# A change to a kernel

A Trainium2 kernel in Tile for eight cores. Each change is traced through the code before it is run; then its result is given, and at the end why.

## The inputs

From the reference program:

~~~python
kernel_name = 'mk_seq_postln_d1_jaxref_r8_668b85'
~~~

The reference program's inputs, by name, type and shape, before any split over the cores:

~~~text
L0_attn_x: bfloat16 [1, 2048, 128]
L0_attn_q_proj_weight: bfloat16 [128, 128]
L0_attn_k_proj_weight: bfloat16 [128, 128]
L0_attn_v_proj_weight: bfloat16 [128, 128]
L0_attn_o_proj_weight: bfloat16 [128, 128]
L0_ffn_ln1_w: bfloat16 [128]
L0_ffn_ln1_b: bfloat16 [128]
L0_ffn_w_qkv: bfloat16 [128, 384]
L0_ffn_w_proj: bfloat16 [128, 128]
L0_ffn_ln2_w: bfloat16 [128]
L0_ffn_ln2_b: bfloat16 [128]
L0_ffn_gate_w: bfloat16 [128, 8]
L0_ffn_gate_b: bfloat16 [8]
L0_ffn_w1: bfloat16 [8, 128, 512]
L0_ffn_w2: bfloat16 [8, 512, 128]
~~~

## The kernel

This version passes the check below.

~~~python
import numpy as np
import ml_dtypes
from concourse import mybir
import concourse.bass as bass
AF = mybir.ActivationFunctionType
ALU = mybir.AluOpType
F32 = mybir.dt.float32
F16 = mybir.dt.float16
BF = mybir.dt.bfloat16
U32 = mybir.dt.uint32
G8 = [list(range(8))]
SCALE = float(1.0 / np.sqrt(8.0))
EPS = 1e-5
SHIFT2 = 40.0
def input_shard_spec():
    return {}
def _tables():
    inv = 1.0 / 10000.0 ** (np.arange(0, 8, 2, dtype=np.float32) / 8)
    ang = np.arange(2048, dtype=np.float32)[:, None] * inv.astype(np.float32)
    cos, sin = np.cos(ang), np.sin(ang)
    p = np.arange(128)
    d = p % 8
    C = cos[:, d // 2].T
    S = sin[:, d // 2].T * np.where(d % 2 == 0, -1.0, 1.0)[:, None]
    CS = np.stack([C, S], 1).reshape(128, 2, 16, 16, 8)
    CS = np.ascontiguousarray(CS.transpose(2, 0, 1, 4, 3)).reshape(4, 4, 128, 2, 128)
    CS = np.ascontiguousarray(CS.transpose(0, 2, 3, 1, 4)).reshape(4, 128, 2, 512).astype(np.float16)
    hm = (p[:, None] // 8 == np.arange(16)[None, :]).astype(np.float32)
    r, pp = p[:, None] // 16, p[:, None] % 16
    ii = np.arange(16)[None, :]
    dm = np.stack([np.where(8 * pp + r <= 8 * ii + c, 3e38, 0.0) for c in range(8)], 1)
    kk = np.arange(128)[None, :]
    cau = (128 * np.arange(8)[:, None] + 8 * (kk % 16) + kk // 16)[None] - 8 * p[:, None, None]
    ipm = np.zeros((128, 256), np.float32)
    ipm[p, p] = 1.0
    ipm[p, 128 + (p ^ 1)] = 1.0
    return CS, hm, dm.astype(ml_dtypes.bfloat16), ipm.astype(ml_dtypes.bfloat16), cau.astype(np.float16)
def kernel(tc, ins, outs):
    nc = tc.nc
    CS, hm, dm, ipm, cau = _tables()
    d_cs = nc.inline_tensor(CS, name="tab_cs")
    d_hm = nc.inline_tensor(hm, name="tab_hm")
    d_dm = nc.inline_tensor(np.ascontiguousarray(dm), name="tab_dm")
    d_id = nc.inline_tensor(np.eye(128, dtype=np.float32), name="tab_id")
    d_ip = nc.inline_tensor(ipm, name="tab_ip")
    d_cau = nc.inline_tensor(np.ascontiguousarray(cau), name="tab_cau")
    d_io = nc.inline_tensor(np.tile(np.arange(8, dtype=np.float32), (128, 1)), name="tab_iota")
    LO, HI = float(2.0 ** -120), float(2.0 ** 100)
    x = ins["L0_attn_x"]
    out = outs[0]
    with (
        tc.sbuf_pool(name="const", bufs=1) as cp,
        tc.sbuf_pool(name="pp", bufs=6) as ppool,
        tc.sbuf_pool(name="wk", bufs=2) as wk,
        tc.psum_pool(name="sc", bufs=2) as scp,
        tc.psum_pool(name="acc", bufs=1) as accp,
        tc.psum_pool(name="ms", bufs=2) as msp,
    ):
        head = tc.manual_schedule(engines={mybir.EngineType.PE, mybir.EngineType.Activation, mybir.EngineType.DVE})
        head.__enter__()
        pid = nc.vector.partition_id()
        xn = cp.tile([128, 2, 1024], BF, name="xn")
        xv = x[0].rearrange("(t p r) d -> p t (r d)", t=2, p=128, r=8)
        wq = cp.tile([128, 4, 128], BF, name="wq")
        ip = cp.tile([128, 256], BF, name="ip")
        idf = cp.tile([128, 128], F32, name="idf")
        cs = cp.tile([128, 2, 2048], F16, name="cs")
        hmt = cp.tile([128, 16], F32, name="hmt")
        dma = cp.tile([128, 8, 16], BF, name="dma")
        iot = cp.tile([128, 8], F32, name="iot")
        idb = ip[:, 0:128]
        def wld(eng, n, k):
            eng.dma_start(out=wq[:, n, :], in_=ins[f"L0_attn_{k}_proj_weight"][:, :])
        nc.sync.dma_start(out=xn[:, 0, :], in_=xv[:, 0, :])
        nc.scalar.dma_start(out=ip[:], in_=d_ip[:])
        wld(nc.sync, 1, "k")
        nc.scalar.dma_start(out=hmt[:], in_=d_hm[:])
        wld(nc.sync, 0, "q")
        nc.sync.dma_start(out=cs[:, :, 0:512], in_=d_cs[:][0])
        nc.sync.dma_start(out=cs[:, :, 512:1024], in_=d_cs[:][1])
        wld(nc.sync, 2, "v")
        nc.sync.dma_start(out=xn[:, 1, :], in_=xv[:, 1, :])
        nc.sync.dma_start(out=dma[:], in_=d_dm[:])
        nc.sync.dma_start(out=cs[:, :, 1024:1536], in_=d_cs[:][2])
        nc.sync.dma_start(out=cs[:, :, 1536:2048], in_=d_cs[:][3])
        wld(nc.sync, 3, "o")
        nc.sync.dma_start(out=idf[:], in_=d_id[:])
        wqkv = cp.tile([128, 384], BF, name="wqkv")
        nc.sync.dma_start(out=wqkv[:], in_=ins["L0_ffn_w_qkv"][:, :])
        wpr = cp.tile([128, 128], BF, name="wpr")
        nc.sync.dma_start(out=wpr[:], in_=ins["L0_ffn_w_proj"][:, :])
        lnb = cp.tile([128, 4], BF, name="lnb")
        for n, k in enumerate(("ln1_w", "ln1_b", "ln2_w", "ln2_b")):
            nc.sync.dma_start(out=lnb[:, n:n + 1], in_=ins[f"L0_ffn_{k}"][:].rearrange("(p o) -> p o", o=1))
        gwb = cp.tile([128, 8], BF, name="gwb")
        nc.sync.dma_start(out=gwb[:], in_=ins["L0_ffn_gate_w"][:, :])
        gbb = cp.tile([1, 8], BF, name="gbb")
        nc.sync.dma_start(out=gbb[:], in_=ins["L0_ffn_gate_b"][:].rearrange("(o e) -> o e", o=1))
        nc.sync.dma_start(out=iot[:], in_=d_io[:])
        w1 = cp.tile([128, 8, 512], BF, name="w1")
        nc.sync.dma_start(out=w1[:], in_=ins["L0_ffn_w1"][:, :, :].rearrange("e d h -> d e h"))
        w2 = cp.tile([128, 4, 8, 128], BF, name="w2")
        for c in range(4):
            nc.sync.dma_start(out=w2[:, c, :, :], in_=ins["L0_ffn_w2"][:, 128 * c:128 * c + 128, :].rearrange("e p d -> p e d"))
        mh = cp.tile([128, 2], F32, name="mh")
        nc.vector.memset(mh[:], -0.5)
        one1 = cp.tile([1, 128], F32, name="one1")
        nc.vector.memset(one1[:], 1.0)
        v1 = cp.tile([128, 16, 16, 9], F16, name="v1")
        nc.gpsimd.memset(v1[:, :, :, 8:9], 1.0)
        dP = [cp.tile([128, 16, 128], BF, name=f"dP{k}") for k in range(8)]
        for k in range(1, 8):
            nc.gpsimd.memset(dP[k][:, :, 0:16 * k], 0.0)
        pays = []
        for t in range(2):
            pay = cp.tile([128, 272], F16, name=f"pay{t}")
            nc.gpsimd.memset(pay[:, 128:272].rearrange("p (h e) -> p h e", e=9)[:, :, 8:9], 1.0)
            pays.append(pay)
        rxs = [cp.tile([128, 8, 272], F16, name=f"rx{t}") for t in range(2)]
        ros = [cp.tile([128, 8, 128], BF, name=f"ro{t}") for t in range(2)]
        recs = cp.tile([128, 4, 16], F32, name="recs")
        xT = cp.tile([128, 2, 8, 8, 16], BF, name="xT")
        xTf = xT[:].rearrange("p t k r q -> p (t k r q)")
        k1 = cp.tile([128, 2048], F16, name="k1")
        wT = cp.tile([128, 6, 128], BF, name="wT")
        qbd1 = cp.tile([128, 2, 16, 128], F16, name="qbd1")
        qbd2 = cp.tile([128, 2, 16, 128], F16, name="qbd2")
        hmx = cp.tile([128, 16, 128], F16, name="hmx")
        dmt = cp.tile([128, 16], BF, name="dmt")
        xoT = cp.tile([128, 2, 128], BF, name="xoT")
        WQ, WQS, WK, WKS, WV, WO = range(6)
        def tr_w(specs, cpy=None, pool=msp, tag="ms"):
            ps = pool.tile([128, 2, 128], BF, name="ps_w", tag=tag)
            for n, (src, sw, dst) in enumerate(specs):
                nc.tensor.transpose(ps[:, n, :], wq[:, src, :], ip[:, 128 * sw:128 * sw + 128])
            d0 = specs[0][2]
            (cpy or nc.vector.tensor_copy)(wT[:, d0:d0 + len(specs), :], ps[:, 0:len(specs), :])
        def half_x(t, hf, cpy):
            ps = msp.tile([128, 4, 128], BF, name="ps_x", tag="ms")
            for r in range(4):
                nc.tensor.transpose(ps[:, r, :], xn[:, t, 512 * hf + 128 * r:512 * hf + 128 * r + 128], idb)
            cpy(xT[:, t, :, 4 * hf:4 * hf + 4, :].rearrange("p k r q -> p r k q"), ps[:].rearrange("p r (k q) -> p r k q", q=16))
        def kmm(kb0, nb, pool, tag):
            n = 128 * nb
            ps = pool.tile([128, 2, 256], F32, name="ps_k", tag=tag)
            for w in range(2):
                nc.tensor.matmul(ps[:, w, 0:n], wT[:, (WK, WKS)[w], :], xTf[:, 128 * kb0:128 * kb0 + n], start=True, stop=True)
            return ps
        def kmul(kb0, nb, ps):
            n = 128 * nb
            t1 = wk.tile([128, 2, 256], F16, name="rt1", tag="rt1", bufs=3)
            nc.vector.tensor_tensor(t1[:, :, 0:n], ps[:, :, 0:n], cs[:, :, 128 * kb0:128 * kb0 + n], op=ALU.mult)
            return t1
        def kadd(kb0, nb, t1, eng):
            n = 128 * nb
            eng.tensor_tensor(k1[:, 128 * kb0:128 * kb0 + n], t1[:, 0, 0:n], t1[:, 1, 0:n], op=ALU.add)
        def kpart(kb0, nb, pool, tag, add=None):
            kadd(kb0, nb, kmul(kb0, nb, kmm(kb0, nb, pool, tag)), add or nc.vector)
        def chunk_v(ch, cpy=None):
            ps = msp.tile([128, 4, 128], F32, name="ps_v", tag="ms")
            for b in range(4):
                o = 512 * ch + 128 * b
                nc.tensor.matmul(ps[:, b, :], xTf[:, o:o + 128], wT[:, WV, :], start=True, stop=True)
            (cpy or nc.vector.tensor_copy)(v1[:, 4 * ch:4 * ch + 4, :, 0:8], ps[:].rearrange("p b (h e) -> p b h e", e=8))
        def bd(dst, src, h0=0, h1=16, eng=None):
            (eng or nc.vector).tensor_tensor(dst[:, h0:h1, :], hmx[:, h0:h1, :], src.unsqueeze(1).to_broadcast([128, h1 - h0, 128]), op=ALU.mult)
        def q_x(t):
            nc.vector.tensor_copy(xoT[:, t, :].rearrange("p (k q) -> p k q", q=16), xT[:, t, :, bass.ds(pid, 1), :].rearrange("p k o q -> p k (o q)"))
        def q_mm(t):
            ps = msp.tile([128, 2, 128], F32, name="ps_q", tag="ms")
            for w in range(2):
                nc.tensor.matmul(ps[:, w, :], wT[:, (WQ, WQS)[w], :], xoT[:, t, :], start=True, stop=True)
            return ps
        def q_mul(t, ps):
            tq = cs[:, :, 1024 * t:1024 * t + 1024].rearrange("p w (k r q) -> p w k r q", k=8, r=8)
            t1 = wk.tile([128, 2, 128], F16, name="qt", tag="qt")
            nc.vector.tensor_tensor(t1[:].rearrange("p w (k q) -> p w k q", q=16), ps[:].rearrange("p w (k q) -> p w k q", q=16), tq[:, :, :, bass.ds(pid, 1), :].rearrange("p w k o q -> p w k (o q)"), op=ALU.mult)
            return t1
        def q_add(t1):
            q1 = wk.tile([128, 128], F16, name="q1", tag="q1")
            nc.vector.tensor_tensor(q1[:], t1[:, 0, :], t1[:, 1, :], op=ALU.add)
            return q1
        pend = []
        def flush(k=0):
            while len(pend) > k:
                pend.pop(0)()
        LAG = 2
        def group(qbd, t, acc, subs, bias=0.0, nm=None):
            ps = scp.tile([128, 2, 512], F32, name="ps_s", tag="sc")
            off = 0
            pvs = []
            for kT, vfn, h0, nh, first, last, i0, diag in subs:
                n = 128 - i0
                hb = nh // 2
                w = hb * n
                for b in range(2):
                    o = ps[:, b, off:off + w]
                    hs = slice(h0 + b * hb, h0 + (b + 1) * hb)
                    if nm is not None:
                        nc.tensor.matmul(o, one16[:], nm[:, hs, i0:128], start=True, stop=False)
                    if nm is not None and diag:
                        nc.tensor.matmul(o, idb, dmn[:, 0:hb, 0:n], start=False, stop=False)
                    nc.tensor.matmul(o, kT, qbd[:, t, hs, i0:128], start=nm is None, stop=True)
                if diag:
                    P = dP[i0 // 16][:, h0:h0 + nh, :]
                else:
                    P = ppool.tile([128, 8, 128], BF, name="P", tag="P")
                pvs.append((P, off, w, subs[len(pvs)]))
                off += w
            for P, o, w, (kT, vfn, h0, nh, first, last, i0, diag) in pvs:
                hb = nh // 2
                nc.scalar.activation(P[:, 0:nh, i0:128].rearrange("p (b j) n -> p b j n", b=2), ps[:, :, o:o + w].rearrange("p b (j n) -> p b j n", j=hb), AF.Exp, scale=SCALE, bias=bias)
                if diag:
                    pv = P[:, 0:nh, i0:i0 + 16]
                    nc.vector.tensor_tensor(pv, pv, dmt[:].unsqueeze(1).to_broadcast([128, nh, 16]), op=ALU.min)
            def do_pv():
                for P, o, w, (kT, vfn, h0, nh, first, last, i0, diag) in pvs:
                    for j in range(nh):
                        nc.tensor.matmul(acc[:, h0 + j, :], P[:, j, :], vfn(h0 + j), start=first and h0 + j == 0, stop=last, skip_group_check=True)
            pend.append(do_pv)
            flush(LAG)
        def rstd(src, dst):
            nc.gpsimd.tensor_tensor(dst, src, mh[:, 0:src.shape[1]], op=ALU.pow)
        def ln_stats(y):
            st = wk.tile([128, 6], F32, name="st", tag="st")
            nc.vector.bn_stats(st[:], y)
            mv = wk.tile([128, 2], F32, name="mv", tag="mv")
            nc.vector.bn_aggr(mv[:], st[:])
            return mv
        x1s = [cp.tile([128, 128], F32, name=f"x1_{t}") for t in range(2)]
        def normalise(acc, ri):
            rec = recs[:, ri, :]
            nc.vector.reciprocal(rec, acc[:, :, 8])
            att = wk.tile([128, 16, 8], F16, name="att", tag="att")
            nc.vector.tensor_tensor(att[:], acc[:, :, 0:8], rec.unsqueeze(2).to_broadcast([128, 16, 8]), op=ALU.mult)
            return att
        idh = cp.tile([128, 128], F16, name="idh")
        nc.gpsimd.tensor_copy(idh[:], idb[:])
        lnf = cp.tile([128, 4], F32, name="lnf")
        gwf = cp.tile([128, 8], F32, name="gwf")
        gbf = cp.tile([1, 8], F32, name="gbf")
        def proj(att, w, res, name):
            ps = msp.tile([128, 128], F16, name="ps_at", tag="ms")
            nc.tensor.transpose(ps[:], att[:].rearrange("p h e -> p (h e)"), idh[:])
            aT = wk.tile([128, 128], F16, name="aT", tag="aT")
            nc.vector.tensor_copy(aT[:], ps[:])
            yield
            py = msp.tile([128, 128], F32, name="ps_y", tag="ms")
            nc.tensor.matmul(py[:], aT[:], w, start=True, stop=True)
            y = wk.tile([128, 128], F32, name=name, tag=name)
            nc.vector.tensor_tensor(y[:], py[:], res, op=ALU.add)
            yield
            return y
        def fin1(t, acc):
            att = normalise(acc, t)
            yield
            y = yield from proj(att, wT[:, WO, :], xn[:, t, bass.ds(pid * 128, 128)], "y1")
            mv = ln_stats(y[:])
            tt = wk.tile([128, 2], F32, name="tt", tag="tt")
            nc.vector.tensor_scalar(tt[:, 0:1], mv[:, 1:2], EPS, None, op0=ALU.add)
            rt = wk.tile([128, 1], F32, name="rt", tag="rt")
            nc.vector.reciprocal(rt[:], tt[:, 0:1])
            nc.vector.tensor_scalar(tt[:, 1:2], mv[:, 1:2], rt[:], EPS, op0=ALU.mult, op1=ALU.add)
            rr = wk.tile([128, 2], F32, name="rr", tag="rr")
            rstd(tt[:], rr[:])
            yield
            x1 = x1s[t]
            nc.vector.tensor_scalar(x1[:], y[:], mv[:, 0:1], rr[:, 0:1], op0=ALU.subtract, op1=ALU.mult)
            z = wk.tile([128, 128], F32, name="z", tag="z")
            nc.vector.tensor_scalar(z[:], x1[:], rr[:, 1:2], None, op0=ALU.mult)
            yield
            pz = msp.tile([128, 128], F32, name="ps_z", tag="ms")
            nc.tensor.transpose(pz[:], z[:], idf[:])
            xf = wk.tile([128, 128], F32, name="xf", tag="xf")
            nc.vector.tensor_scalar(xf[:], pz[:], lnf[:, 0:1], lnf[:, 1:2], op0=ALU.mult, op1=ALU.add)
            xh = wk.tile([128, 2, 128], F16, name="xh", tag="xh")
            nc.vector.tensor_copy(xh[:, 0, :], xf[:])
            nc.vector.tensor_tensor(xh[:, 1, :], xf[:], xh[:, 0, :], op=ALU.subtract)
            yield
            yield
            pay = pays[t]
            pk = msp.tile([128, 128], F32, name="ps_k2", tag="ms")
            for q in range(2):
                nc.tensor.matmul(pk[:], wqkv[:, 128:256], xh[:, q, :], start=q == 0, stop=q == 1)
            nc.vector.tensor_copy(pay[:, 0:128], pk[:])
            yield
            pv = msp.tile([128, 128], F32, name="ps_v2", tag="ms")
            for q in range(2):
                nc.tensor.matmul(pv[:], xh[:, q, :], wqkv[:, 256:384], start=q == 0, stop=q == 1)
            nc.vector.tensor_copy(pay[:, 128:272].rearrange("p (h e) -> p h e", e=9)[:, :, 0:8], pv[:].rearrange("p (h e) -> p h e", e=8))
            yield
            with tc.collective(replica_groups=G8, shared_outs=[rxs[t][:]], sems=1) as cc:
                (r,) = cc.sems
                cc.remote_dma_broadcast_einops(rxs[t][:], pay[:], remote_sem=r, repeat="R p f -> S p R f")
                cc.wait_inc(r, 16, acquire=[rxs[t][:]])
            pq = msp.tile([128, 128], F32, name="ps_q2", tag="ms")
            for q in range(2):
                nc.tensor.matmul(pq[:], wqkv[:, 0:128], xh[:, q, :], start=q == 0, stop=q == 1)
            q2 = wk.tile([128, 128], F16, name="q2", tag="q2")
            nc.vector.tensor_copy(q2[:], pq[:])
            yield
            bd(qbd2[:, t], q2[:], 0, 8)
            yield
            bd(qbd2[:, t], q2[:], 8, 16)
            yield
        bads = cp.tile([128, 2], F16, name="bads")
        rxb = cp.tile([128, 8, 2], F16, name="rxb")
        ones1 = cp.tile([128, 1], F16, name="ones1")
        nc.gpsimd.memset(ones1[:], 1.0)
        preok = cp.tile([128, 16], F32, name="preok")
        avg = cp.tile([128, 128], F32, name="avg")
        nc.gpsimd.memset(avg[:], 1.0 / 128.0)
        wgc = cp.tile([128, 8], F32, name="wgc")
        gB = cp.tile([128, 8], F32, name="gB")
        iou = cp.tile([128, 8], U32, name="iou")
        def in_range(dst, src, prev):
            nc.vector.scalar_tensor_tensor(dst, src, LO, prev, op0=ALU.is_ge, op1=ALU.mult)
            nc.vector.scalar_tensor_tensor(dst, src, HI, dst, op0=ALU.is_le, op1=ALU.mult)
        def flag_pre():
            nc.vector.memset(preok[:], 1.0)
            for ri in range(3):
                in_range(preok[:], recs[:, ri, :], preok[:])
        def flag_local():
            in_range(preok[:], recs[:, 3, :], preok[:])
            fm = wk.tile([128, 1], F32, name="fm", tag="fm")
            nc.vector.tensor_reduce(fm[:], preok[:], axis=mybir.AxisListType.X, op=ALU.min)
            nc.vector.tensor_scalar(bads[:], fm[:].to_broadcast([128, 2]), -1.0, 1.0, op0=ALU.mult, op1=ALU.add)
        def flag_send():
            with tc.collective(replica_groups=G8, shared_outs=[rxb[:]], sems=1) as cc:
                (r,) = cc.sems
                cc.remote_dma_broadcast_einops(rxb[:], bads[:], remote_sem=r, repeat="R p f -> S p R f")
                cc.wait_inc(r, 16, acquire=[rxb[:]])
        fi = cp.tile([1, 1], mybir.dt.int32, name="fi")
        def flag_value():
            pf = msp.tile([1, 16], F32, name="ps_f", tag="ms")
            nc.tensor.matmul(pf[:], ones1[:], rxb[:].rearrange("p r f -> p (r f)"), start=True, stop=True)
            fs = wk.tile([1, 1], F32, name="fs", tag="fs")
            nc.vector.tensor_reduce(fs[:], pf[:], axis=mybir.AxisListType.X, op=ALU.add)
            nc.vector.tensor_copy(fi[:], fs[:])
        def gate_consts():
            nc.vector.tensor_copy(iou[:], iot[:])
            wg = wk.tile([128, 8], F32, name="wg", tag="wg")
            nc.vector.tensor_scalar(wg[:], gwf[:], lnf[:, 2:3], None, op0=ALU.mult)
            yield
            yield
            pm = msp.tile([128, 2, 8], F32, name="ps_g", tag="ms")
            nc.tensor.matmul(pm[:, 0, :], avg[:], wg[:], start=True, stop=True)
            nc.tensor.matmul(pm[:, 1, :], one1[:], gbf[:], start=True, stop=False)
            nc.tensor.matmul(pm[:, 1, :], lnf[:, 3:4].to_broadcast([128, 128]), gwf[:], start=False, stop=True)
            nc.vector.tensor_tensor(wgc[:], wg[:], pm[:, 0, :], op=ALU.subtract)
            nc.vector.tensor_copy(gB[:], pm[:, 1, :])
            yield
        def rstd1(mv, name):
            r = wk.tile([128, 1], F32, name=name, tag=name)
            nc.vector.tensor_scalar(mv[:, 1:2], mv[:, 1:2], EPS, None, op0=ALU.add)
            nc.gpsimd.tensor_tensor(r[:], mv[:, 1:2], mh[:, 0:1], op=ALU.pow)
            return r
        def send_out(t, cur):
            mv = ln_stats(cur[:])
            rr = rstd1(mv, "rro")
            ob = wk.tile([128, 128], BF, name="ob", tag="ob")
            nc.vector.tensor_scalar(ob[:], cur[:], mv[:, 0:1], rr[:], op0=ALU.subtract, op1=ALU.mult)
            with tc.collective(replica_groups=G8, shared_outs=[ros[t][:]], sems=1) as cc:
                (r,) = cc.sems
                cc.remote_dma_broadcast_einops(ros[t][:], ob[:], remote_sem=r, repeat="R p f -> S p R f")
                cc.wait_inc(r, 16, acquire=[ros[t][:]])
            nc.sync.dma_start(out=out[0].rearrange("(t p r) d -> t p (r d)", t=2, p=128, r=8)[t], in_=ros[t][:].rearrange("p r d -> p (r d)"))
        def gate(t, acc, tail, fill, hook):
            x1 = x1s[t]
            att = normalise(acc, 2 + t)
            if tail:
                hook(0)
            fill(2)
            yield
            ps = msp.tile([128, 128], F16, name="ps_at", tag="ms")
            nc.tensor.transpose(ps[:], att[:].rearrange("p h e -> p (h e)"), idh[:])
            aT = wk.tile([128, 128], F16, name="aT", tag="aT")
            nc.vector.tensor_copy(aT[:], ps[:])
            fill(1)
            yield
            py = msp.tile([128, 128], F32, name="ps_y", tag="ms")
            nc.tensor.matmul(py[:], aT[:], wpr[:], start=True, stop=True)
            x2 = wk.tile([128, 128], F32, name="x2", tag="x2")
            nc.vector.tensor_tensor(x2[:], py[:], x1[:], op=ALU.add)
            fill(1)
            mv = ln_stats(x2[:])
            rr = rstd1(mv, "rr2")
            r0 = wk.tile([128, 128], F32, name="r0", tag="r0")
            nc.gpsimd.tensor_tensor(r0[:], x1[:], x2[:], op=ALU.add)
            if tail:
                hook(1)
            yield
            px = msp.tile([128, 128], F32, name="ps_z", tag="ms")
            nc.tensor.transpose(px[:], x2[:], idf[:])
            xt = wk.tile([128, 128], F32, name="xt2", tag="xt2")
            (nc.scalar.copy if tail else nc.vector.tensor_copy)(xt[:], px[:])
            fill(2)
            yield
            pl = msp.tile([128, 8], F32, name="ps_l", tag="ms")
            nc.tensor.matmul(pl[:], xt[:], wgc[:], start=True, stop=True)
            lg = wk.tile([128, 8], F32, name="lg", tag="lg")
            nc.vector.scalar_tensor_tensor(lg[:], pl[:], rr[:], gB[:], op0=ALU.mult, op1=ALU.add)
            z = wk.tile([128, 128], F16, name="zh", tag="zh")
            nc.vector.tensor_scalar(z[:], x2[:], mv[:, 0:1], rr[:], op0=ALU.subtract, op1=ALU.mult)
            mx = wk.tile([128, 8], F32, name="mx", tag="mx")
            nc.vector.max(mx[:], lg[:])
            ix = wk.tile([128, 8], U32, name="ix", tag="ix")
            nc.vector.max_index(ix[:], mx[:], lg[:])
            ohh = wk.tile([128, 8], F16, name="ohh", tag="ohh")
            nc.vector.tensor_tensor(ohh[:], iou[:], ix[:, 0:1].to_broadcast([128, 8]), op=ALU.is_equal)
            fill(2)
            pz = msp.tile([128, 128], F16, name="ps_zh", tag="ms")
            nc.tensor.transpose(pz[:], z[:], idh[:])
            xh = wk.tile([128, 128], F16, name="xg", tag="xg")
            if tail:
                nc.scalar.activation(xh[:], pz[:], AF.Identity, scale=lnf[:, 2:3], bias=lnf[:, 3:4])
            else:
                nc.vector.tensor_scalar(xh[:], pz[:], lnf[:, 2:3], lnf[:, 3:4], op0=ALU.mult, op1=ALU.add)
            fill(2)
            yield
            if not tail:
                yield
            return r0, ohh, xh
        def mask_x(xm, xh, ohh, e0, n, pool, tag):
            po = pool.tile([128, n, 128], F32, name="ps_oh", tag=tag)
            for e in range(n):
                nc.tensor.matmul(po[:, e, :], ohh[:, e0 + e:e0 + e + 1].to_broadcast([128, 128]), idh[:], start=True, stop=True)
            nc.vector.tensor_tensor(xm[:, e0:e0 + n, :], po[:], xh[:].unsqueeze(1).to_broadcast([128, n, 128]), op=ALU.mult)
        def fin2a(t, acc):
            r0, ohh, xh = yield from gate(t, acc, False, lambda n: None, None)
            xm = wk.tile([128, 8, 128], F16, name="xm", tag="xm")
            for hf in range(2):
                mask_x(xm, xh, ohh, 4 * hf, 4, msp, "ms")
                yield
            flag_pre()
            oh = wk.tile([128, 8], F32, name="oh", tag="oh")
            nc.vector.tensor_scalar(oh[:], ohh[:], 0.5, None, op0=ALU.mult)
            ph = msp.tile([128, 4, 128], F32, name="ps_h", tag="ms")
            for c in range(4):
                for e in range(8):
                    nc.tensor.matmul(ph[:, c, :], w1[:, e, 128 * c:128 * c + 128], xm[:, e, :], start=e == 0, stop=e == 7)
                    if e % 4 == 3:
                        yield
            hT = wk.tile([128, 4, 128], F16, name="hT", tag="hT", bufs=1)
            u = wk.tile([128, 4, 128], F32, name="gu", tag="gu", bufs=1)
            hs = wk.tile([128, 4, 128], F32, name="hs", tag="hs", bufs=1)
            nc.vector.tensor_copy(hs[:], ph[:])
            nc.vector.tensor_tensor(u[:], hs[:], hs[:], op=ALU.mult)
            nc.vector.scalar_tensor_tensor(u[:], u[:], float(1.0 / 0.044715), hs[:], op0=ALU.add, op1=ALU.mult)
            yield
            yield
            nc.scalar.activation(u[:], u[:], AF.Tanh, scale=float(np.sqrt(2 / np.pi) * 0.044715))
            nc.vector.scalar_tensor_tensor(hT[:], u[:], 1.0, hs[:], op0=ALU.add, op1=ALU.mult)
            yield
            yield
            cur = r0
            for hf in range(2):
                py = msp.tile([128, 4, 128], F32, name="ps_y2", tag="ms")
                for c in range(4):
                    nc.tensor.matmul(py[:], hT[:, c, :], w2[:, c, 4 * hf:4 * hf + 4, :], start=c == 0, stop=c == 3)
                    if c < 3:
                        yield
                for e in range(4):
                    nxt = wk.tile([128, 128], F32, name="x3", tag="x3")
                    nc.vector.scalar_tensor_tensor(nxt[:], py[:, e, :], oh[:, 4 * hf + e:4 * hf + e + 1], cur[:], op0=ALU.mult, op1=ALU.add)
                    cur = nxt
                yield
            send_out(t, cur)
            yield
        def fin2b(t, acc, hook):
            jn = [0]
            jk = accp.tile([128, 512], F32, name="junk", tag="aA")
            def fill(n):
                for _ in range(n):
                    nc.tensor.matmul(jk[:], wqkv[:, 0:128], w1[:, jn[0] % 8, :], start=True, stop=True)
                    jn[0] += 1
            nc.scalar.activation(gel[:], mh[:, 0:1], AF.Gelu_apprx_tanh)
            r0, ohh, xh = yield from gate(t, acc, True, fill, hook)
            xm = wk.tile([128, 8, 128], F16, name="xm", tag="xm")
            mask_x(xm, xh, ohh, 0, 2, msp, "ms")
            mask_x(xm, xh, ohh, 2, 2, msp, "ms")
            py = accp.tile([128, 128], F32, name="ps_yb", tag="aB")
            hTs = {}
            def first(p):
                ph = scp.tile([128, 2, 4, 128], F32, name="ps_hb", tag="sc")
                for e in range(2):
                    for c in range(4):
                        nc.tensor.matmul(ph[:, e, c, :], w1[:, 2 * p + e, 128 * c:128 * c + 128], xm[:, 2 * p + e, :], start=True, stop=True)
                hTs[p] = wk.tile([128, 2, 4, 128], F16, name="hTb", tag="hTb")
                nc.scalar.activation(hTs[p][:], ph[:], AF.Gelu_apprx_tanh)
            def second(p):
                for e in range(2):
                    for c in range(4):
                        nc.tensor.matmul(py[:], hTs[p][:, e, c, :], w2[:, c, 2 * p + e, :], start=p + e + c == 0, stop=p == 3 and e == 1 and c == 3)
            first(0)
            mask_x(xm, xh, ohh, 4, 2, msp, "ms")
            first(1)
            mask_x(xm, xh, ohh, 6, 2, msp, "ms")
            second(0)
            first(2)
            second(1)
            first(3)
            second(2)
            if hook:
                hook(2)
            second(3)
            cur = wk.tile([128, 128], F32, name="x3", tag="x3")
            nc.vector.tensor_tensor(cur[:], py[:], r0[:], op=ALU.add)
            yield
            send_out(t, cur)
            yield
        gel = cp.tile([128, 1], F32, name="gel")
        def step(gen, n=1):
            for _ in range(n):
                if gen is not None and next(gen, 1) is None:
                    pass
        def chain(*fs):
            for f in fs:
                f()
                yield
        VC, SC = nc.vector.tensor_copy, nc.scalar.copy
        jsrc = cp.tile([128, 512], BF, name="jsrc")
        nc.vector.memset(jsrc[:], 0.0)
        jkt = accp.tile([128, 512], F32, name="junk0", tag="aB")
        def warm(n):
            for _ in range(n):
                nc.tensor.matmul(jkt[:], jsrc[:, 0:128], jsrc[:], start=True, stop=True)
        warm(6)
        half_x(0, 0, SC)
        tr_w([(1, 0, WK), (1, 1, WKS)], VC, scp, "sc")
        half_x(0, 1, VC)
        tr_w([(0, 0, WQ), (0, 1, WQS)], VC, scp, "sc")
        nc.scalar.copy(hmx[:], hmt[:].unsqueeze(2).to_broadcast([128, 16, 128]))
        kps = kmm(0, 1, scp, "sc")
        q_x(0)
        qps = q_mm(0)
        tr_w([(2, 0, WV)], SC, scp, "sc")
        warm(1)
        t1 = kmul(0, 1, kps)
        t2 = q_mul(0, qps)
        kadd(0, 1, t1, nc.vector)
        q1 = q_add(t2)
        chunk_v(0, SC)
        bd(qbd1[:, 0], q1[:], 0, 4)
        bd(qbd1[:, 0], q1[:], 4, 8)
        half_x(1, 0, SC)
        half_x(1, 1, SC)
        head.__exit__(None, None, None)
        nc.vector.tensor_copy(dmt[:], dma[:, bass.ds(pid, 1), :].rearrange("p o i -> p (o i)"))
        bd(qbd1[:, 0], q1[:], 8, 16)
        accA1 = accp.tile([128, 16, 9], F32, name="accA1", tag="aA")
        accB1 = accp.tile([128, 16, 9], F32, name="accB1", tag="aB")
        def blk(t, kb, h0, nh, lastkb):
            i0 = 16 * (kb - 8 * t) if kb >= 8 * t else 0
            return (k1[:, 128 * kb:128 * kb + 128], lambda h: v1[:, kb, h, :], h0, nh, kb == 0, kb == lastkb, i0, kb >= 8 * t)
        def l1(t, acc, lastkb, *items, nm=None):
            group(qbd1, t, acc, [blk(t, kb, h0, nh, lastkb) for kb, h0, nh in items], nm=nm)
        qh = {}
        def q_t1():
            qh[0] = q_mul(1, q_mm(1))
        def q_t1b():
            qh[1] = q_add(qh[0])
        def late_consts():
            nc.gpsimd.tensor_copy(lnf[:], lnb[:])
            nc.gpsimd.tensor_copy(gwf[:], gwb[:])
            nc.gpsimd.tensor_copy(gbf[:], gbb[:])
        PL = nc.gpsimd
        KP = lambda kb, nb=2, eng=None: (lambda: kpart(kb, nb, msp, "ms", eng))
        def seqf(*fs):
            def go():
                for f in fs:
                    f()
            return go
        bg = chain(seqf(KP(1, 1), lambda: q_x(1)), KP(2), seqf(q_t1, q_t1b),
                   lambda: (bd(qbd1[:, 1], qh[1][:], 0, 8), bd(qbd1[:, 1], qh[1][:], 8, 16, PL)),
                   KP(4), lambda: chunk_v(1), KP(6), lambda: None, lambda: tr_w([(3, 0, WO)]),
                   seqf(KP(8, 1), late_consts), KP(9, 1), lambda: chunk_v(2), KP(10, 1), KP(11, 1), KP(12, 1), KP(13, 1), lambda: chunk_v(3), KP(14, 1), KP(15, 1))
        with tc.manual_schedule(engines={mybir.EngineType.PE, mybir.EngineType.Activation}):
            A = lambda *it: (lambda: l1(0, accA1, 7, *it))
            B = lambda *it: (lambda: l1(1, accB1, 7, *it))
            H = lambda k: [(k, 0, 8), (k, 8, 8)]
            b0, b1, b2, b3, b4, b5, b6, b7 = (H(k) for k in range(8))
            seq = [A(i) for k in range(3) for i in H(k)]
            seq += [B(b0[0]), A((4, 0, 16)), B(b0[1]), A((3, 0, 8), (6, 0, 8)), B(b1[0]), A((3, 8, 8), (6, 8, 8)), B(b1[1]),
                    A((5, 0, 16), (7, 0, 16)), B(b2[0]), B(b2[1]), B(b3[0]), B(b3[1])]
            seq2 = [B(b4[0]), B(b4[1])] + [B(i) for k in (8, 9) for i in H(k)] + [B(b5[0]), B(b5[1])]
            seq2 += [B((10, 0, 8), (15, 0, 8)), B(b6[0]), B((11, 0, 8), (14, 0, 8)), B((12, 0, 16)), B((10, 8, 8), (15, 8, 8)), B(b6[1]),
                     B((13, 0, 16)), B((11, 8, 8), (14, 8, 8)), B(b7[0]), B(b7[1])]
            for g in seq:
                g()
                step(bg)
            f1a = None
            for n, g in enumerate(seq2):
                g()
                step(bg)
                if n >= 2:
                    f1a = f1a or fin1(0, accA1)
                    step(f1a)
            step(f1a, 50)
            accA2 = accp.tile([128, 16, 9], F32, name="accA2", tag="aA")
            def l2(t, src, slot, acc, first, last, nm=None):
                rx = rxs[src]
                vv = rx[:, slot, 128:272].rearrange("p (h e) -> p h e", e=9)
                for h0 in (0, 8):
                    group(qbd2, t, acc, [(rx[:, slot, 0:128], lambda h: vv[:, h, :], h0, 8, first, last, 0, False)], bias=-SHIFT2 if nm is None else 0.0, nm=nm)
                    yield
            f1b = None
            for s in range(8):
                for _ in l2(0, 0, s, accA2, s == 0, False):
                    if f1b is None and s >= 1:
                        f1b = fin1(1, accB1)
                    step(f1b)
            step(f1b, 50)
            gc = gate_consts()
            for s in range(8):
                for _ in l2(0, 1, s, accA2, False, s == 7):
                    step(gc)
            accB2 = accp.tile([128, 16, 9], F32, name="accB2", tag="aB")
            f2a = None
            cnt = 0
            for src in range(2):
                for s in range(8):
                    for _ in l2(1, src, s, accB2, src == 0 and s == 0, src == 1 and s == 7):
                        cnt += 1
                        if cnt == 2:
                            f2a = fin2a(0, accA2)
                        step(f2a)
            flush()
            step(f2a, 50)
            def hook(k):
                (flag_local, flag_send, flag_value)[k]()
            step(fin2b(1, accB2, hook), 60)
        flagv = nc.values_load(fi[0:1, 0:1], min_val=0, max_val=4096)
        with tc.If(flagv > 0):
            one16 = cp.tile([16, 128], F32, name="one16")
            nc.vector.memset(one16[:], 1.0)
            dmn = cp.tile([128, 8, 128], BF, name="dmn")
            nc.gpsimd.memset(dmn[:], 0.0)
            nc.vector.tensor_scalar(dmn[:, :, 0:16], dmt[:].unsqueeze(1).to_broadcast([128, 8, 16]), 1.0, -1e30, op0=ALU.is_lt, op1=ALU.mult)
            cau_t = cp.tile([128, 8, 128], F16, name="cau_t")
            nc.sync.dma_start(out=cau_t[:], in_=d_cau[:])
            cf = cp.tile([128, 1], F32, name="cf")
            nc.vector.tensor_copy(cf[:], iot[:, bass.ds(pid, 1)])
            cmask = cp.tile([128, 8, 128], F32, name="cmask")
            nc.vector.tensor_scalar(cmask[:], cau_t[:], cf[:], -3e38, op0=ALU.is_gt, op1=ALU.mult)
            sm = cp.tile([128, 512], F32, name="sm")
            mxs = cp.tile([128, 16, 4], F32, name="mxs")
            mxm = cp.tile([128, 16], F32, name="mxm")
            nmb = cp.tile([16, 16, 128], F32, name="nmb")
            def rowmax(qbd, t, chunks):
                for h in range(16):
                    for n, (kc, mk) in enumerate(chunks):
                        ps = scp.tile([128, 512], F32, name="ps_m", tag="sc")
                        nc.tensor.matmul(ps[:], qbd[:, t, h, :], kc, start=True, stop=True)
                        src = ps
                        if mk is not None:
                            nc.vector.tensor_tensor(sm[:], ps[:], mk, op=ALU.add)
                            src = sm
                        nc.vector.tensor_reduce(mxs[:, h, n:n + 1], src[:], axis=mybir.AxisListType.X, op=ALU.max)
                nc.vector.tensor_reduce(mxm[:], mxs[:, :, 0:len(chunks)], axis=mybir.AxisListType.X, op=ALU.max)
                pm = msp.tile([16, 128], F32, name="ps_mt", tag="ms")
                nc.tensor.transpose(pm[:], mxm[:], idf[:])
                mt = wk.tile([16, 128], F32, name="mt", tag="mt")
                nc.vector.tensor_scalar(mt[:], pm[:], -1.0, None, op0=ALU.mult)
                nc.vector.tensor_tensor(nmb[:], mt[:].unsqueeze(1).to_broadcast([16, 16, 128]), idf[0:16, 0:16].unsqueeze(2).to_broadcast([16, 16, 128]), op=ALU.mult)
            for t in range(2):
                cm = cmask[:].rearrange("p k n -> p (k n)")
                rowmax(qbd1, t, [(k1[:, 512 * c:512 * c + 512], None if c < 2 * t else cm[:, 512 * (c - 2 * t):512 * (c - 2 * t) + 512]) for c in range(2 * t + 2)])
                acc = accp.tile([128, 16, 9], F32, name=f"accS{t}", tag="aA")
                for kb in range(8 * t + 8):
                    for h0 in (0, 8):
                        l1(t, acc, 8 * t + 7, (kb, h0, 8), nm=nmb)
                flush()
                step(fin1(t, acc), 60)
            for t in range(2):
                rowmax(qbd2, t, [(rxs[src][:, 4 * a:4 * a + 4, 0:128], None) for src in range(2) for a in range(2)])
                acc = accp.tile([128, 16, 9], F32, name=f"accT{t}", tag="aA")
                for src in range(2):
                    for sl in range(8):
                        for _ in l2(t, src, sl, acc, src == 0 and sl == 0, src == 1 and sl == 7, nmb):
                            pass
                flush()
                step(fin2b(t, acc, lambda k: None), 60)
~~~

## The check

Each version is built for the chip and then run in the instruction-level simulator with its race detector on. The run must end, and the outputs must be finite and agree with the reference within bounds. A version can fail by a data race, a semaphore race, a deadlock, NaN or inf, wrong values, a read of memory that it has not written, or a refusal by the build. The simulator fills memory that was never written with NaN and refuses most reads of bytes that still belong to an earlier tile. Tile gives a tile its slot at its first write; tiles of one tag take their slots in the order in which the code first writes them, while other ready work may be reordered; a deadlock over slots is found when the kernel is built.

## Change 1, to the kernel above

~~~diff
--- before.py
+++ after.py
@@ -58,6 +58,8 @@
     ):
         head = tc.manual_schedule(engines={mybir.EngineType.PE, mybir.EngineType.Activation, mybir.EngineType.DVE})
         head.__enter__()
+        jsrc = cp.tile([128, 512], BF, name="jsrc")
+        nc.vector.memset(jsrc[:], 0.0)
         pid = nc.vector.partition_id()
         xn = cp.tile([128, 2, 1024], BF, name="xn")
         xv = x[0].rearrange("(t p r) d -> p t (r d)", t=2, p=128, r=8)
@@ -109,12 +111,9 @@
         v1 = cp.tile([128, 16, 16, 9], F16, name="v1")
         nc.gpsimd.memset(v1[:, :, :, 8:9], 1.0)
         dP = [cp.tile([128, 16, 128], BF, name=f"dP{k}") for k in range(8)]
-        for k in range(1, 8):
-            nc.gpsimd.memset(dP[k][:, :, 0:16 * k], 0.0)
         pays = []
         for t in range(2):
             pay = cp.tile([128, 272], F16, name=f"pay{t}")
-            nc.gpsimd.memset(pay[:, 128:272].rearrange("p (h e) -> p h e", e=9)[:, :, 8:9], 1.0)
             pays.append(pay)
         rxs = [cp.tile([128, 8, 272], F16, name=f"rx{t}") for t in range(2)]
         ros = [cp.tile([128, 8, 128], BF, name=f"ro{t}") for t in range(2)]
@@ -519,8 +518,6 @@
                 f()
                 yield
         VC, SC = nc.vector.tensor_copy, nc.scalar.copy
-        jsrc = cp.tile([128, 512], BF, name="jsrc")
-        nc.vector.memset(jsrc[:], 0.0)
         jkt = accp.tile([128, 512], F32, name="junk0", tag="aB")
         def warm(n):
             for _ in range(n):
@@ -530,7 +527,10 @@
         tr_w([(1, 0, WK), (1, 1, WKS)], VC, scp, "sc")
         half_x(0, 1, VC)
         tr_w([(0, 0, WQ), (0, 1, WQS)], VC, scp, "sc")
-        nc.scalar.copy(hmx[:], hmt[:].unsqueeze(2).to_broadcast([128, 16, 128]))
+        nc.scalar.copy(hmx[:, 0:8, :], hmt[:, 0:8].unsqueeze(2).to_broadcast([128, 8, 128]))
+        nc.gpsimd.tensor_copy(hmx[:, 8:16, :], hmt[:, 8:16].unsqueeze(2).to_broadcast([128, 8, 128]))
+        for k in range(1, 8):
+            nc.gpsimd.memset(dP[k][:, :, 0:16 * k], 0.0)
         kps = kmm(0, 1, scp, "sc")
         q_x(0)
         qps = q_mm(0)
@@ -545,9 +545,8 @@
         bd(qbd1[:, 0], q1[:], 4, 8)
         half_x(1, 0, SC)
         half_x(1, 1, SC)
+        bd(qbd1[:, 0], q1[:], 8, 16)
         head.__exit__(None, None, None)
-        nc.vector.tensor_copy(dmt[:], dma[:, bass.ds(pid, 1), :].rearrange("p o i -> p (o i)"))
-        bd(qbd1[:, 0], q1[:], 8, 16)
         accA1 = accp.tile([128, 16, 9], F32, name="accA1", tag="aA")
         accB1 = accp.tile([128, 16, 9], F32, name="accB1", tag="aB")
         def blk(t, kb, h0, nh, lastkb):
@@ -561,6 +560,8 @@
         def q_t1b():
             qh[1] = q_add(qh[0])
         def late_consts():
+            for pay in pays:
+                nc.gpsimd.memset(pay[:, 128:272].rearrange("p (h e) -> p h e", e=9)[:, :, 8:9], 1.0)
             nc.gpsimd.tensor_copy(lnf[:], lnb[:])
             nc.gpsimd.tensor_copy(gwf[:], gwb[:])
             nc.gpsimd.tensor_copy(gbf[:], gbb[:])
@@ -571,7 +572,9 @@
                 for f in fs:
                     f()
             return go
-        bg = chain(seqf(KP(1, 1), lambda: q_x(1)), KP(2), seqf(q_t1, q_t1b),
+        def dmt_own():
+            nc.vector.tensor_copy(dmt[:], dma[:, bass.ds(pid, 1), :].rearrange("p o i -> p (o i)"))
+        bg = chain(seqf(KP(1, 1), dmt_own, lambda: q_x(1)), KP(2), seqf(q_t1, q_t1b),
                    lambda: (bd(qbd1[:, 1], qh[1][:], 0, 8), bd(qbd1[:, 1], qh[1][:], 8, 16, PL)),
                    KP(4), lambda: chunk_v(1), KP(6), lambda: None, lambda: tr_w([(3, 0, WO)]),
                    seqf(KP(8, 1), late_consts), KP(9, 1), lambda: chunk_v(2), KP(10, 1), KP(11, 1), KP(12, 1), KP(13, 1), lambda: chunk_v(3), KP(14, 1), KP(15, 1))
~~~

### Trace

1. Hunks in order.
 - `jsrc` tile and its DVE memset move to just after `head.__enter__()`, before `partition_id`.
 - The Pool memsets of `dP[1..7]` and of column 8 of each `pay` head leave the setup section.
 - The old `jsrc` lines go.
 - The ACT copy into `hmx` is cut to heads 0:8; Pool `tensor_copy` writes heads 8:16; the `dP` memsets follow it.
 - `bd(qbd1[:, 0], q1[:], 8, 16)` moves inside `head`; the DVE copy into `dmt` is removed there.
 - The `pay` memsets enter `late_consts`.
 - The `dmt` copy becomes `dmt_own`, called in the first item of `bg`.
 No tag, shape, bank or hand-written semaphore changes.

2. `jsrc`. The write `nc.vector.memset(jsrc[:], 0.0)` still precedes `warm(6)`, whose matmuls read it. It is a `bufs=1` const tile under its own name, so no other tile shares its slot. Closed.

3. `hmx` split. Are the operands legal on Pool? `hmt` and `hmx` are both SBUF, and the Trainium skill (GPSIMD Engine Reference) denies Pool only PSUM and lists `tensor_copy` among its operations. Slices 0:8 and 8:16 cover all 16 heads. `bd(...,0,4)` and `(4,8)` read the ACT half; `bd(...,8,16)` reads the Pool half, which is written earlier in the code. DVE's fixed order in `head` merely waits for Pool, and that Pool copy needs only `hmt`'s DMA. No cycle.

4. `dP`. Before, `dP[k][:, :, 0:16*k]` was zeroed in setup; now it is zeroed before `kps`. `do_pv` reads all 128 columns of `P`; the first use of `dP[1]` is in the third group, long after in the code. `dP[0]` needs no zeros because `i0` is 0. Closed.

5. `pay`. Column 8 is now set in item 10 of `bg`: KP(1,1), KP(2), q, bd, KP(4), chunk_v, KP(6), None, tr_w, then `late_consts`. `seq` has 6+12 = 18 groups, each followed by `step(bg)`, so item 10 runs after the tenth group. `fin1` starts only at `n >= 2` of `seq2`, and its broadcast reads `pay[:]` later still. The data columns 128:272 with e 0:8 are written in `fin1`. Closed.

6. Moved `bd`. It reads `q1`, produced by `q_add(t2)` above, and `hmx[:, 8:16]`. Its reader is group `A((0,8,8))`, after `head`. `q1` has tag "q1" with two slots, and the next `q1` comes only in `q_t1b`. Closed.

7. `dmt`. Question: is the first read after the first write? Writer, only one: `dmt_own`, inside `seqf(KP(1, 1), dmt_own, ...)`. `chain` is a generator, so building `bg` runs nothing; the body first runs at the first `next`. The driver is
 `for g in seq:` / `g()` / `step(bg)`.
 So trip 1 runs the group first.

8. Trip 1 by hand: `g = A((0,0,8))` calls `l1(0, accA1, 7, (0,0,8))`, then `blk(0,0,0,8,7)`. There `kb >= 8*t` is 0 >= 0, so diag is True and `i0` is 0. In `group`, P = `dP[0][:, 0:8, :]`; Exp writes it; then, because diag holds, at once
 `nc.vector.tensor_tensor(pv, pv, dmt[:].unsqueeze(1).to_broadcast([128, nh, 16]), op=ALU.min)`.
 Is this deferred? Only `do_pv` is appended to `pend`; the min is issued in the body of `group`. So `dmt` is read in trip 1 before any line has written it. Then `step(bg)` writes it.

9. Can scheduling rescue it? The second manual schedule fixes PE and Activation, leaving DVE free. But dependencies follow code order: the later write is a write-after-read against this min and must come behind it. No other line writes `dmt`, and `dmt` is a const tile with no earlier contents. Trip 2, `A((0,8,8))`, is after the write and sound, as are the middle trip (`A((4,0,16))`) and the last.

10. Remaining place: `q_x(1)` and KP(1,1) still share the first item; `k1` block 1 is written after trip 1 and first read in trip 3. The `If` block reads `dmt` much later. Both sound.

11. Weighing: one fault, certain on every schedule: the first diagonal group's mask reads `dmt` with no slot or contents yet. If the bytes were reached they would be the NaN fill, but the unwritten read itself comes before any NaN in an output. Forecast: failure as a read of memory never written.

Verdict before the run: it reads memory that it has not written, or goes out of bounds (chance of passing: 3 in 100).

### Result

The version read memory that it had not written, or went out of bounds.

~~~text
concourse.bass_interp.WorkerFailure: Worker process crashed during simulation: 1 (exit code 1), 2 (exit code 1), 3 (exit code 1), 4 (exit code 1), 5 (exit code 1), 6 (exit code 1), 7 (exit code 1), 8 (exit code 1)
Worker 1 raised RuntimeError: Attempt to read data for sbuf tensor dmt_188 (id: 46) accessed memory that's uninitialized
(The other workers' errors are in this exception's `raised`, and on stderr.)
~~~

## Trying a fix

Step 8 found this fault: the message's `dmt_188`, "accessed memory that's uninitialized", is the `dmt` that the first diagonal group's min reads. The repair must trace the write before the first diagonal group's min; a direct call of `dmt_own` before `for g in seq:` does so outside `head`, as intended.

~~~diff
--- before.py
+++ after.py
@@ -575,5 +575,6 @@
         def dmt_own():
             nc.vector.tensor_copy(dmt[:], dma[:, bass.ds(pid, 1), :].rearrange("p o i -> p (o i)"))
-        bg = chain(seqf(KP(1, 1), dmt_own, lambda: q_x(1)), KP(2), seqf(q_t1, q_t1b),
+        dmt_own()
+        bg = chain(seqf(KP(1, 1), lambda: q_x(1)), KP(2), seqf(q_t1, q_t1b),
                    lambda: (bd(qbd1[:, 1], qh[1][:], 0, 8), bd(qbd1[:, 1], qh[1][:], 8, 16, PL)),
                    KP(4), lambda: chunk_v(1), KP(6), lambda: None, lambda: tr_w([(3, 0, WO)]),
~~~

The only write of `dmt` now precedes every group in code order, so each min depends on it. Its source `dma` is loaded early, and the copy needs nothing from a group, so no cycle arises. No tile or slot is added. The remaining risk is a fault that the early stop hid, in the split `hmx` or the moved `pay` and `dP` memsets; each is still written before its reader, so a pass is expected. Chance of passing: 93 in 100.

The patched version passed the check.

The pass confirms that writing `dmt` before the first group ends the uninitialized read and that no further fault stops this check; the patched version was not run on a chip. The patch cures the fault. It gives up only the copy's place in `bg`, behind the first group. The line after `head.__exit__`, where the kernel had the copy, would also do. No run tested the split `hmx` or the moved memsets alone.

## Why change 1 failed

The check refuses most reads of memory that was never written, this min's read of `dmt` among them, and Tile takes its dependencies from the order in which the code issues the instructions. A write issued after a read must follow that read and cannot supply it.

Before the change, the copy after `head.__exit__` stood ahead of every group and so ahead of every min.

By the code a chip would mask the first eight heads of block 0 with leftover SBUF bytes, so the harm is real (not run).

The trace in hindsight. The deciding steps are 7 and 8, which hold: `chain` is lazy, `g()` precedes `step(bg)`, and the min is issued inside `group` and not deferred with `do_pv`. Step 9 rightly rules out a rescue by reordering.

The recount holds too. `seq` has 6 + 12 = 18 groups, `late_consts` is in the tenth item of `bg`, `dP[1]` is first used in the third group, and `k1` block 1 is written after the first group and read in the third.

The patched version keeps the `hmx` split, the later `dP` memsets and the `pay` memsets in `late_consts`, so its pass agrees with steps 3 to 5 as far as the simulator goes.

To carry over. When a tile's first write is moved into a generator that is stepped between groups of work, go through the trips by hand up to the step that holds the write and see whether any group that reads the tile is issued before that step.
